# A change to a kernel

A Trainium2 kernel in raw Bass. Each change is traced through the code before it is run; then its result is given, and at the end why.

## The inputs

From the reference program:

~~~python
kernel_name = 'mk_conv_preact_d4_conv_nchw64_r2_d1e8b8'
~~~

The reference program's inputs, by name, type and shape:

~~~text
x: float32 [32, 32, 32, 32]
L0_conv_Wg: float32 [32, 8]
L0_conv_bg: float32 [8]
L0_conv_Wexp: float32 [8, 32, 32, 3, 3]
L0_conv_bexp: float32 [8, 32]
L1_conv_w_route: float32 [4, 32]
L1_conv_b_route: float32 [4]
L1_conv_w_experts: float32 [4, 32, 32, 3, 3]
L2_conv_codebook: float32 [512, 32]
L3_conv_w_grid: float32 [18, 32]
L3_conv_b_grid: float32 [18]
L3_conv_w_conv: float32 [32, 32, 3, 3]
~~~

## The kernel

This version passes the check below. Parts that the changes do not touch are left out, as marked.

~~~python
from contextlib import ExitStack
import numpy as np
import concourse.bass as bass
from concourse import mybir
ALU = mybir.AluOpType
ACT = mybir.ActivationFunctionType
AX = mybir.AxisListType
F32 = mybir.dt.float32
U32 = mybir.dt.uint32
B, C, H, W = 32, 32, 32, 32
PIX = H * W
IMG = 4
GROUPS = B // IMG
P = IMG * C
PS = 8
NV = H // PS + 1
PATCHES = NV * NV
WIN = PS + 2
G0 = NV * PS + 2
WROW = WIN * WIN
CUT = PS * WIN
# ... lines 22 to 29 left out
KC = NBLK // XB
XW = BLK + 1
SET = IMG
HALVES = 2
HELD = 4
TURNED = 3
DENSE = 3
STRUNG = HALVES * DENSE
FETCHED = TAPS - STRUNG
TENTS = 3
SPREADS = 4
FETCHES = 3
SHIFT = 14
# ... lines 43 to 50 left out
TILES = PIX // 128
# ... lines 52 to 55 left out
EXPERT = 3 * C * 3 * C
PICK = EXPERT // 2
ITEMS = PATCHES * IMG
SLICES = 3
XS = IMG * NV * CUT
SLICE = XS + IMG * NV * 3 * C
KEPT = 4
SLICED = 16 * (3 * IMG + 1)
STEPS = 8
PIECE = C // STEPS
GROUP_TILES = 32
SCORE_HALVES = 20
# ... lines 68 to 70 left out
INPUTS = ["x", "Wg", "bg", "Wexp", "Wexp_t", "bexp", "w_route", "b_route", "w_mix", "codebook", "codebook_t",
          "w_grid", "b_grid", "w_conv", "ident", "gate_of", "ones",
          "first_rank", "grid", "row_at", "column_at"]
def build(nc, A):
    ctx = ExitStack()
    with ctx:
# ... lines 77 to 85 left out
        rank = sb("rank_sb", [ITEMS, E0])
        grid = sb("grid_sb", [128, 2, TILES * TAPS])
        wg = sb("wg_sb", [C, E0])
        bg = sb("bg_sb", [ITEMS, E0])
# ... lines 90 to 109 left out
        xs0 = [a[0:3 * C, 0:XS].rearrange("p (i n s) -> p i n s", i=IMG, s=CUT) for a in slices]
# ... lines 111 to 113 left out
        zrow = arena[0:96, PICK:PICK + ZCUTS * 128].rearrange("p (m n) -> p m n", m=ZCUTS)
        raw = arena[:, 2 * SLICE:].rearrange("p (k i n) -> p k i n", k=KC, i=IMG)
        wsum = sb("wsum", [128, PATCHES])
        feat = sb("feat", [ITEMS, C])
        feat_t = sb("feat_t", [C, ITEMS])
        lg = sb("lg", [ITEMS, 6, E0])
        mx = sb("mx", [ITEMS, 4])
        expert = sb("expert", [ITEMS, 2], U32)
        hot = sb("hot", [2 * C + E0, ITEMS])
# ... lines 123 to 129 left out
        mix = sb("mix", [3 * C, IMG, 3 * C])
# ... lines 131 to 138 left out
        near = sb("near", [128, 2, IMG, TILES, STRUNG, XW])
        block = sb("block", [128, IMG * TILES, STRUNG])
        rowsum_sb = sb("rowsum", [128, G0, NV])
        rowsum = rowsum_sb[:]
        z = sb("z", [128, TILES, IMG, STRUNG])
        lent = sb("lent", [128, SPREADS * STRUNG * 128 + 2 * IMG * KC * XW * C])
        zs = lent[:, 0:SPREADS * STRUNG * 128].rearrange("p (u n) -> p u n", u=SPREADS)
        floors = sb("floors", [128, 2, IMG * TILES, FETCHED])
        rests = sb("rests", [128, 2, IMG * TILES, FETCHED])
        away = sb("away", [128, 2, IMG * TILES, FETCHED])
        share = sb("share", [128, 2, IMG * TILES * FETCHED, 2, 2])
        place = sb("place", [128, IMG * TILES * FETCHED])
        corner = sb("corner", [128, 2, IMG * TILES * FETCHED], U32)
        fetched = sb("fetched", [128, FETCHES, FETCHED, CORNERS, C])
        weighted = sb("weighted", [128, TURNED, CORNERS, FETCHED, C])
# ... lines 154 to 159 stand in the diff
        first_xs = xs0 + [lent[0:3 * C, XS * n:XS * (n + 1)].rearrange("p (i n s) -> p i n s", i=IMG, s=CUT)
                          for n in range(NV - SLICES)]
        first_w = w0 + [a.rearrange("p (n i d o) -> p n i d o", i=IMG, d=3, o=C)
                        for a in (lent[0:3 * C, 2 * XS:2 * XS + SLICE - XS],
                                  strip[0:3 * C].rearrange("p u c x -> p (u c x)"))]
        samp = sb("samp", [128, TURNED, HALVES * PARTK])
        samp_t = sb("samp_t", [PARTK, SET, 3, 128])
        fin = sb("fin", [128, PIX])
        cbsq = fin[0:C, 0:CODES]
# ... lines 169 to 176 left out
        w_dram = nc.dram_tensor("picked_weights", [ITEMS, 2, PICK], F32).ap()
        win_dram = nc.dram_tensor("windows", [IMG, C * PATCHES, WROW], F32).ap()
        sum_dram = nc.dram_tensor("window_means", [IMG, C * PATCHES], F32).ap()
        y_dram = nc.dram_tensor("y_patches", [IMG, C * PATCHES, PS * PS], F32).ap()
        z_dram = [nc.dram_tensor(f"z_rows_{h}", [TILES * IMG, STRUNG * 128], F32).ap() for h in range(2)]
# ... lines 182 to 191 left out
        win_out = [sem(f"win_out{i}") for i in range(IMG)]
        sliced = [sem(f"sliced{n}") for n in range(SLICES)]
        expert_ready = sem("expert_ready")
        w_picked = [sem(f"w_picked{h}") for h in range(2)]
        w_out = sem("w_out")
# ... lines 197 to 201 left out
        first_in = [sem(f"first_in{v}") for v in range(NV)]
# ... lines 203 to 215 left out
        conv0_done = sem("conv0_done")
# ... lines 217 to 229 left out
        conv1_done = sem("conv1_done")
# ... lines 231 to 261 left out
        pairs_out = [sem(f"pairs_out{h}") for h in range(2)]
        top_out = [sem(f"top_out{h}") for h in range(2)]
        corner_ready = sem("corner_ready")
        fetched_in = [sem(f"fetched_in{u}") for u in range(FETCHES)]
        weighed = sem("weighed")
        samp_turned = sem("samp_turned")
        samp_sb = sem("samp_sb")
        conv3_done = sem("conv3_done")
        result_sb = sem("result_sb")
# ... lines 271 to 291 stand in the diff
        for name in ("spell", "pick", "norm3", "rows", "near"):
            ON_POOL[name] = (0, 1)
# ... lines 294 to 302 stand in the diff
            POOL_SUMS.append(POOL_SUMS[-1] + added_by_pool(J))
        def by_pool(J):
# ... lines 305 to 314 stand in the diff
            return sum(drawn_by_act(n, d) == by_act for n in range(j + 1) for d in range(3))
        def draw(j, d, v):
            src = DRAWN[j % 2][d][0:3 * C, 0:PIECE * ITEMS].rearrange("p (o n) -> p n o", o=PIECE)
            o = slice(PIECE * j, PIECE * (j + 1))
            items = IMG * NV
            if v == 1:
                src = src[:, items:3 * items].rearrange("p (s n) o -> p s n o", s=2)
                dst = arena[0:3 * C, 0:2 * SLICE].rearrange("p (s n) -> p s n", s=2)[:, :, XS:].rearrange(
                    "p s (n d o) -> p s n d o", d=3, o=C)[:, :, :, d, o]
            else:
                src = src[:, items * v:items * (v + 1)]
# ... lines 326 to 333 left out
        def _(sp):
            for dst, src in (
                (ident[:], A["ident"]), (spread[:, 0, :], A["gate_of"]),
                (ones[:], A["ones"]), (rank[:], A["first_rank"]), (grid[:], A["grid"]),
                (bg[:], A["bg"].partition_broadcast(ITEMS)), (wg[:], A["Wg"]),
                (row_at[:], A["row_at"]), (column_at[:], A["column_at"].partition_broadcast(128)),
# ... lines 340 to 342 left out
            sp.dma_start(spread[0:E0, 1, :], A["bexp"]).then_inc(loaded, 16)
            for i in range(IMG):
                r = slice(C * i, C * (i + 1))
                sp.dma_start(wgrid[r, 2 * TAPS * i:2 * TAPS * (i + 1)], A["w_grid"]).then_inc(loaded, 16)
            def store(b, h):
                sp.wait_ge(fin_ready, 2 * b + h + 1)
                sp.dma_start(A["out"][P * b:P * (b + 1), 512 * h:512 * (h + 1)],
                             fin[:, 512 * h:512 * (h + 1)]).then_inc(stored[h], 16)
            def spread_rows(N):
                if N >= ALL:
                    return
                b, n = divmod(N, GROUP_TILES)
# ... lines 355 to 359 left out
                sp.dma_start(zs[:, N % SPREADS, :],
                             bass.AP(src.tensor, src.offset + STRUNG * 128 * n, [[0, 128], [1, STRUNG * 128]])
# ... lines 362 to 382 left out
            def half(J):
                N, d = divmod(J, HALVES)
                if d > 0:
                    return
                b, n = divmod(N, GROUP_TILES)
# ... lines 388 to 398 left out
            def windows(k):
                sp.wait_ge(win_ready, k + 1)
                if k == 1:
                    for v in range(NV):
                        sp.wait_ge(first_in[v], 16 * 3 * IMG)
                elif k > 1:
                    sp.wait_ge(sliced[0], SLICED * 2 * (k - 1))
                    sp.wait_ge(sliced[1], SLICED * 2 * (k - 1))
                    sp.wait_ge(sliced[2], SLICED * (k - 1))
                for i in range(IMG):
                    sp.dma_start(win_dram[i].rearrange("(c n) s -> c (n s)", c=C),
# ... lines 410 to 416 stand in the diff
                    for dy in range(3):
                        sp.dma_start(xs1[C * dy:C * (dy + 1), i], xp1[C * i:C * (i + 1), G1 * dy:G1 * (dy + H)]
                                     ).then_inc(stacked[i // 2], 16)
            def load_first(v):
                for i in range(IMG):
                    if v == 0:
                        sp.wait_ge(win_out[i], 16)
                    a = win_dram[i].rearrange("(p c) s -> c p s", c=C)[:, NV * v:NV * (v + 1)]
                    for dy in range(3):
                        sp.dma_start(first_xs[v][C * dy:C * (dy + 1), i], a[:, :, dy * WIN:dy * WIN + CUT]
                                     ).then_inc(first_in[v], 16)
            def load_slice(k, v):
                if v >= SLICES:
                    sp.wait_ge(conv0_done, NV * k + v - SLICES + 1)
                elif v == 0:
                    for i in range(IMG):
# ... lines 433 to 438 stand in the diff
                for i in range(IMG):
                    a = win_dram[i].rearrange("(p c) s -> c p s", c=C)[:, NV * v:NV * (v + 1)]
                    for dy in range(3):
                        sp.dma_start(xs0[s][C * dy:C * (dy + 1), i], a[:, :, dy * WIN:dy * WIN + CUT]
                                     ).then_inc(sliced[s], 16)
                sp.dma_start(w0[s].rearrange("p n i d o -> p (n i) (d o)"),
                             w_dram[IMG * NV * v:IMG * NV * (v + 1)].rearrange("n h (p w) -> (h p) n w", w=3 * C)
                             ).then_inc(sliced[s], 16)
            def front(g):
                k = g + 1 if g + 1 < GROUPS else None
                def at(name, first=0, end=None):
                    for J in halves_at(g, name, first, end):
                        half(J)
                full = MOST * C // PATCHES
                def y_out_rows(part, rows, n0, n1):
                    sp.wait_ge(yc_done, NV * g + rows)
# ... lines 455 to 465 left out
                at("row0", 0, 3)
                if g > 0:
                    load_slice(g, 2)
                at("row0", 3)
                if g > 0:
                    load_slice(g, SLICES)
                for v in range(1, NV - 1):
                    at(f"row{v}")
                    if g > 0 and v + SLICES < NV:
                        load_slice(g, v + SLICES)
                    if v == 2 and k:
                        features_out(k)
                y_out_rows(0, NV - 1, 0, MOST)
                if k:
                    features_in(k)
                y_in_rows(0, 0, full)
                y_out_rows(1, NV, MOST, PATCHES)
                at("y", 0, 2)
                y_in_rows(1, full, C)
                at("y", 2)
                if k:
# ... lines 487 to 508 stand in the diff
                load_picture(g)
                if g > 0:
                    pair_top(g)
                at("near", 1)
                if g == 0:
                    sp.wait_ge(rows_out, 16)
                    for N in range(2, SPREADS + 1):
                        spread_rows(N)
# ... lines 517 to 523 stand in the diff
            for J in range(LEFT, HALVES * ALL):
                half(J)
            store(GROUPS - 1, 1)
            for h in range(2):
                sp.wait_ge(stored[h], 16 * GROUPS)
        @engines.gpsimd
        def _(pool):
            pool.wait_ge(zeroed, 1)
            for i in range(IMG):
                r = slice(C * i, C * (i + 1))
                pool.dma_start(wroute[r, i, :], A["w_route"]).then_inc(loaded_later, 16)
            pool.dma_start(wmix[:], A["w_mix"]).then_inc(loaded_later, 16)
            pool.dma_start(broute[:], A["b_route"].partition_broadcast(128)).then_inc(loaded_later, 16)
            pool.dma_start(cb2[0:C, :], A["codebook_t"]).then_inc(loaded_later, 16)
            pool.dma_start(bgrid[:], A["b_grid"].partition_broadcast(128)).then_inc(loaded_later, 16)
            for r in range(3):
# ... lines 540 to 556 stand in the diff
                dst = pairs_dram[h]
                for x in (0, TX - 1):
                    pool.dma_start(bass.AP(dst.tensor, dst.offset + 2 * C * x,
                                           [[IMG * TX * 2 * C, TY], [TX * 2 * C, IMG], [1, 2 * C]]),
                                   fetched[0:TY, 0].rearrange("p k q c -> p (k q c)")[:, 0:IMG * 2 * C].rearrange(
                                       "p (i n) -> p i n", i=IMG)).then_inc(edges_out[h], 16)
                for y, a in ((0, 0), (TY - 1, 1)):
                    pool.dma_start(bass.AP(dst.tensor, dst.offset + 2 * C * (IMG * TX * y + 1) + C * a,
                                           [[2 * C, W], [TX * 2 * C, IMG], [1, C]]),
                                   fetched[0:W, 0].rearrange("p k q c -> p (k q c)")[:, 0:IMG * C].rearrange(
                                       "p (i n) -> p i n", i=IMG)).then_inc(edges_out[h], 16)
            def fetch(N, k):
                if N >= ALL:
                    return
                b, n = divmod(N, GROUP_TILES)
# ... lines 572 to 576 left out
                        pool.wait_ge(first_top, 16 * 4)
                    else:
                        pool.wait_ge(top_out[b % 2], 16 * 4 * ((b + 1) // 2))
                    pool.wait_ge(edges_out[b % 2], 16 * 4)
                    if b == 0:
                        pool.wait_ge(edges_out[1], 16 * 4)
                if N >= FETCHES and k == 0:
                    pool.wait_ge(weighed, N - FETCHES + 1)
                at = FETCHED * (TILES * i + t) + k
                pool.indirect_dma_start(fetched[:, N % FETCHES, k].rearrange("p q c -> p (q c)"), None,
# ... lines 587 to 592 stand in the diff
                    pool.wait_ge(conv0_done, NV * k)
                if k > 1:
                    for h in range(2):
                        pool.wait_ge(w_picked[h], 16 * (k - 1))
                for v in range(NV):
                    a = grid0[:, PS * v:PS * v + WIN, :]
                    m = pool.tensor_copy(win[:, NV * v:NV * (v + 1), :].rearrange("p n (r q) -> p n r q", q=WIN),
                                         bass.AP(a.tensor, a.offset, [a.ap[0], [PS, NV], [G0, WIN], [1, WIN]]))
                m.then_inc(win_ready, 1)
            def stack_first():
                pool.wait_ge(xn1_ready, 1)
                for i in range(2, IMG):
                    for dy in range(3):
                        pool.dma_start(xs1[C * dy:C * (dy + 1), i], xp1[C * i:C * (i + 1), G1 * dy:G1 * (dy + H)]
# ... lines 607 to 614 left out
            def look_up(g, t, i):
# ... lines 616 to 619 left out
                pool.indirect_dma_start(words[:, T % HEAVY, i, :], None, A["codebook"],
                                        bass.IndirectOffsetOnAxis(ap=code[:, T % HEAVY, i, 0:1], axis=0)
                                        ).then_inc(words_in[T % HEAVY], 16)
            def subtract(g):
                pool.wait_ge(columns_ready, g + 1)
                if g > 1:
                    pool.wait_ge(strip_read, HALVES * GROUP_TILES * (g - 1))
                shape = [128, IMG * TILES, STRUNG, XW]
                e = near[:, g % 2].rearrange("p i t d x -> p (i t) d x")
                v = pos[:, 0].rearrange("p i (t k) -> p (i t) k", k=TAPS)[:, :, 0:STRUNG].unsqueeze(3)
# ... lines 630 to 632 left out
            def add_columns(J):
                N, d = divmod(J, HALVES)
# ... lines 635 to 642 left out
                pool.tensor_tensor(samp[:, N % TURNED, PARTK * d:PARTK * (d + 1)], y[:, :, 0], y[:, :, 1], ALU.add
                                   ).then_inc(summed, 1)
            def half(J):
                N, d = divmod(J, HALVES)
                if d == 1:
                    fetch(N + FETCHES, 0)
                if J > 0 and added_by_pool(J - 1):
                    add_columns(J - 1)
                if d == 1:
# ... lines 652 to 657 stand in the diff
                k = g + 1 if g + 1 < GROUPS else None
                def at(name, first=0, end=None):
                    for J in halves_at(g, name, first, end):
                        half(J)
                for v in range(NV - 1):
                    at(f"row{v}")
                at("y", 0, 2)
                if k:
                    windows(k)
# ... lines 667 to 683 stand in the diff
                subtract(g)
                if g == 0:
                    top_first()
                at("near")
                if g == 0:
                    for N in range(FETCHES):
                        for n in range(FETCHED):
                            fetch(N, n)
            for J in range(LEFT, HALVES * ALL):
                half(J)
        @engines.scalar
        def _(act):
            def load_x(k):
                if k >= KEPT:
                    act.wait_ge(fin_ready, 2 * (k - KEPT + 1))
                act.dma_start(kept[:, k % KEPT, :], A["x"][P * k:P * (k + 1), :]).then_inc(x_loaded[k % KEPT], 16)
            def root(g, n):
                act.wait_ge(var_ready, root_at(g, n) + 1)
                act.activation(sd[:], ve[:], ACT.Sqrt).then_inc(sd_ready, 1)
# ... lines 703 to 711 left out
            def make_tent(N, piece):
                if N >= ALL:
                    return
                if piece == 0:
                    act.wait_ge(spread_in[N % SPREADS], 16 * (N // SPREADS + 1))
                    if N >= TENTS:
                        act.wait_ge(strip_done, HALVES * (N - TENTS + 1))
                if piece < KC:
                    w = tent[:, N % TENTS].rearrange("p c d n -> p c (d n)")
                    act.activation(w[:, piece], zs[:, N % SPREADS, :], ACT.Abs, bias=row_at[:, piece:piece + 1])
                else:
                    act.drain()
                    w = tent[:, N % TENTS].rearrange("p c d n -> p (c d n)")
                    act.activation(w, w, ACT.Relu, bias=1.0, scale=-1.0).then_inc(tent_ready, 1)
            def order_picture(b, i):
# ... lines 727 to 731 left out
                if b > 1:
                    act.wait_ge(strip_done, HALVES * (GROUP_TILES * (b - 1) - IMG + i + 1))
                act.copy(picture[:, b % 2, i].rearrange("p k (c x) -> p k c x", c=C),
                         raw[:, :, i].rearrange("p k (x y c) -> p k y c x", x=XW, y=2)[:, :, 0]).then_inc(picture_ready, 1)
            def half(J):
                N, d = divmod(J, HALVES)
# ... lines 738 to 741 left out
                if d == 0 and N % GROUP_TILES >= GROUP_TILES - IMG:
                    order_picture(N // GROUP_TILES + 1, N % GROUP_TILES - GROUP_TILES + IMG)
# ... lines 744 to 748 left out
            def draw_first():
                for i in range(IMG):
                    act.wait_ge(win_out[i], 16)
# ... lines 752 to 758 left out
            def route(k):
                act.wait_ge(diff_ready, k + 1)
                act.activation(lg[:, 2], lg[:, 1], ACT.Exp).then_inc(exp_ready, 1)
            def front(g):
                k = g + 1 if g + 1 < GROUPS else None
                def at(name, first=0, end=None):
                    for J in halves_at(g, name, first, end):
                        half(J)
                if k and k >= KEPT:
                    load_x(k)
                at("row0", 0, 3)
                if k:
                    root(k, 0)
                at("row0", 3)
# ... lines 773 to 775 left out
                at("features")
                root(g, 1)
# ... lines 778 to 781 left out
                at("mix")
                if k:
                    route(k)
                at("conv1")
                root(g, 2)
                act.wait_ge(xn2_ready, g + 1)
                def stage(t, i):
                    n = IMG * (TILES * g + t) + i
                    if n >= IMG:
                        act.wait_ge(score_done, n - IMG + 1)
                    act.copy(xs2[2 * C * (i % 2):2 * C * (i % 2) + C, i // 2, :], xn2[C * i:C * (i + 1), 128 * t:128 * (t + 1)]).then_inc(staged2, 1)
                for i in range(IMG):
                    stage(0, i)
                at("norm2")
                for t in range(TILES):
# ... lines 797 to 803 stand in the diff
                at("norm3")
                if g > 0:
                    act.wait_ge(pairs_out[(g - 1) % 2], 16 * 4 * ((g - 1) // 2 + 1))
                    if g == 1:
                        act.wait_ge(first_top, 16 * 4)
                    else:
                        act.wait_ge(top_out[(g - 1) % 2], 16 * 4 * (g // 2))
                for m in range(FLATS):
                    act.wait_ge(cells_t, FLATS * g + m + 1)
# ... lines 813 to 818 left out
                else:
                    act.wait_ge(weighed, GROUP_TILES * (g - 1))
# ... lines 821 to 825 left out
                at("rows", 0, 1)
                at("rows", 1)
                act.wait_ge(rows_turned, g + 1)
                act.copy(zrow, P0[0:96, 0:ZCUTS * 128].rearrange("p (m n) -> p m n", m=ZCUTS)).then_inc(rows_sb, 1)
                act.wait_ge(rows_sb, g + 1)
                act.dma_start(z_dram[g % 2].rearrange("r (d n) -> (r d) n", n=128).rearrange("(m p) n -> p m n", p=96),
                              zrow).then_inc(rows_out, 16)
                at("near", 0, 1)
                act.wait_ge(away_ready, g + 1)
                e = near[:, g % 2].rearrange("p i t d x -> p (i t d x)")
                act.activation(e, e, ACT.Abs)
                act.drain()
                act.activation(e, e, ACT.Relu, bias=1.0, scale=-1.0).then_inc(near_ready, 1)
                at("near", 1)
                if g == 0:
                    act.wait_ge(rows_out, 16)
                    for N in range(2):
                        act.dma_start(zs[:, N, :],
                                      bass.AP(z_dram[0].tensor, z_dram[0].offset + STRUNG * 128 * N,
                                              [[0, 128], [1, STRUNG * 128]])).then_inc(spread_in[N], 16)
                    for piece in range(KC + 1):
                        make_tent(0, piece)
                    for i in range(IMG):
                        order_picture(0, i)
# ... lines 850 to 861 stand in the diff
            for J in range(LEFT, HALVES * ALL):
                half(J)
            copy_samples(ALL - 2)
            copy_samples(ALL - 1)
            copy_result(ALL // SET - 1)
        @engines.vector
        def _(dve):
            def x_of(g):
                return kept[:, g % KEPT, :]
# ... lines 871 to 911 left out
            def draw_first():
                for i in range(IMG):
                    dve.wait_ge(win_out[i], 16)
# ... lines 915 to 927 left out
            def half(J):
                N, d = divmod(J, HALVES)
                b, n = divmod(N, GROUP_TILES)
# ... lines 931 to 934 left out
                if J >= HELD:
                    if added_by_pool(J - HELD):
                        dve.wait_ge(summed, by_pool(J - HELD))
                    elif all(added_by_pool(j) for j in range(J - HELD + 1, J)):
                        dve.drain()
                y = strip[:, J % HELD].rearrange("p (d c) x -> p d c x", d=DENSE)
                w = near[:, b % 2, i, t, DENSE * d:DENSE * (d + 1)].unsqueeze(2)
# ... lines 942 to 993 left out
            def features(k):
                dve.drain()
                a = xp0[:]
                dve.tensor_reduce(rowsum, bass.AP(a.tensor, a.offset, [a.ap[0], [G0, G0], [PS, NV], [1, WIN]]),
# ... lines 998 to 1000 left out
                dve.tensor_reduce(wsum[:].rearrange("p (v h) -> p v h", h=NV),
                                  bass.AP(a.tensor, a.offset, [a.ap[0], [PS * NV, NV], [1, NV], [NV, WIN]]),
                                  AX.X, ALU.add)
                dve.drain()
                dve.tensor_scalar(wsum[:], wsum[:], 1.0 / (WIN * WIN), None, ALU.mult).then_inc(wsum_ready, 1)
            def copy_features(k):
                dve.wait_ge(feat_turned, k + 1)
                dve.tensor_copy(feat_t[:], P4[0:C, 128:128 + ITEMS]).then_inc(feat_sb, 1)
            def route(k):
                dve.wait_ge(logit_ready, k + 1)
                dve.tensor_tensor(lg[:, 0], P4[0:ITEMS, 0:E0], bg[:], ALU.add)
                dve.drain()
                dve.tensor_reduce(mx[:, 0:1], lg[:, 0], AX.X, ALU.max)
                dve.drain()
                dve.tensor_scalar(lg[:, 1], lg[:, 0], mx[:, 0:1], None, ALU.subtract).then_inc(diff_ready, 1)
                dve.scalar_tensor_tensor(out=lg[:, 3], in0=lg[:, 0], scalar=mx[:, 0:1], in1=rank[:],
                                         op0=ALU.is_equal, op1=ALU.mult)
                dve.drain()
                dve.tensor_reduce(mx[:, 1:2], lg[:, 3], AX.X, ALU.max)
                dve.drain()
                if k > 1:
                    for h in range(2):
                        dve.wait_ge(w_picked[h], 16 * (k - 1))
                for h in range(2):
                    m = dve.tensor_scalar(expert[:, h:h + 1], mx[:, 1:2], -2.0, float(2 * E0 + h), ALU.mult, ALU.add)
                m.then_inc(expert_ready, 1)
                dve.tensor_scalar(lg[:, 4], lg[:, 3], mx[:, 1:2], None, ALU.is_equal)
# ... lines 1028 to 1034 left out
            def copy_route(k):
                dve.wait_ge(route_t, k + 1)
                dve.tensor_copy(rt_t[:].rearrange("p n i -> p (n i)"), P4[0:2 * E0, 256:256 + ITEMS]).then_inc(route_t_sb, 1)
# ... lines 1038 to 1040 left out
            def front(g):
                k = g + 1 if g + 1 < GROUPS else None
                xres = x_of(g)
                def at(name, first=0, end=None):
                    for J in halves_at(g, name, first, end):
                        half(J)
                def gate(v):
                    dve.wait_ge(conv0_done, NV * g + v + 1)
# ... lines 1049 to 1057 left out
                for v in range(NV - 1):
                    gate(v)
                    at(f"row{v}", 0, 3)
                    if v == 0 and k:
                        normalise(k)
                    if v == 1 and k:
                        features(k)
                    at(f"row{v}", 3)
                gate(NV - 1)
                at("y")
# ... lines 1068 to 1073 stand in the diff
                    y = yb[:, ROWN * v:ROWN * v + PS * PS * (W // PS)].rearrange("p (h r q) -> p r h q", r=PS, q=PS)
                    dve.tensor_tensor(x, x, y, ALU.add)
                dve.drain()
                grid1 = xp1[:].rearrange("p (h w) -> p h w", w=G1)[:, 1:H + 1, 1:W + 1]
                if g > 0:
                    dve.wait_ge(conv1_done, 2 * g)
                for h in range(2):
                    stat(xres, h)
                at("pool", 0, 1)
                norm(g, 1, xres, grid1).then_inc(xn1_ready, 1)
# ... lines 1084 to 1100 left out
                for e in range(E1):
                    for i in range(IMG):
                        share = sm1[0:3 * C, 0, i, e:e + 1]
                        if e == 0:
                            dve.tensor_scalar(mix[:, i], wmix[:, e, :], share, None, ALU.mult)
                        else:
                            m = dve.scalar_tensor_tensor(out=mix[:, i], in0=wmix[:, e, :], scalar=share, in1=mix[:, i],
                                                         op0=ALU.mult, op1=ALU.add)
                    if e == 1:
                        at("pool", 4)
# ... lines 1111 to 1117 stand in the diff
                    x = xres[:, 512 * h:512 * (h + 1)]
                    dve.tensor_tensor(x, x, PP[h][:, :], ALU.add).then_inc(x2_ready, 1)
                second_residual(0)
                if k:
                    gates(k)
                at("conv1")
                dve.drain()
                stat(xres, 0)
                second_residual(1)
                dve.drain()
# ... lines 1128 to 1130 left out
                at("norm2")
# ... lines 1132 to 1143 left out
                    c = slice(512 * h, 512 * (h + 1))
                    dve.wait_ge(q_done, TILES * g + 4 * (h + 1))
                    dve.tensor_tensor(q2[:, c], P4[:, :], xn2[:, c], ALU.subtract).then_inc(q_read, 1)
                    dve.drain()
                    dve.tensor_tensor(q2[:, c], q2[:, c], xn2[:, c], ALU.add)
                    dve.drain()
                    dve.tensor_tensor(xres[:, c], xres[:, c], q2[:, c], ALU.add)
                    dve.drain()
                for t in range(TILES):
                    for i in range(IMG):
# ... lines 1154 to 1160 stand in the diff
                            copy_gates(k)
                    if t == 5:
                        residual(0)
                        stat(xres, 0)
                at("spell")
                at("pick")
                residual(1)
                norm(g, 3, xres, xn2).then_inc(xn3_ready, 1)
                at("norm3")
# ... lines 1170 to 1186 left out
                px = every[:, 0, :, 0:STRUNG]
                py = every[:, 1, :, 0:STRUNG]
# ... lines 1189 to 1203 left out
                at("rows")
                corners(g, every[:, :, :, STRUNG:TAPS])
                at("near")
            normalise(0)
            features(0)
            prepare()
            copy_features(0)
            route(0)
            gates(0)
            dve.wait_ge(route_t, 1)
            for d in range(3):
                m = dve.tensor_copy(hot[C * d:C * d + E0, :], P4[0:E0, 256:256 + ITEMS])
# ... lines 1216 to 1222 left out
            for J in range(LEFT, HALVES * ALL):
# ... lines 1224 to 1226 left out
        def _(pe):
# ... lines 1228 to 1236 left out
            def turn_samples(N):
                if by_dve(HALVES * N + 1) > 0:
                    pe.wait_ge(samp_ready, by_dve(HALVES * N + 1))
                if by_pool(HALVES * N + 1) > 0:
                    pe.wait_ge(summed, by_pool(HALVES * N + 1))
# ... lines 1242 to 1244 left out
                for r in range(HALVES):
# ... lines 1246 to 1251 left out
            def strips(N, d):
                b, i, j = N // GROUP_TILES, N % IMG, HALVES * N + d
# ... lines 1254 to 1258 left out
                for e in range(DENSE):
                    for c in range(KC):
                        m = pe.matmul(STRIPS[j % 3][:, XW * C * e:XW * C * (e + 1)],
                                      tent[:, N % TENTS, c, DENSE * d + e], picture[:, b % 2, i, c],
                                      start=(c == 0), stop=(c == KC - 1))
                m.then_inc(strip_done, 1)
            def half(J):
                N, d = divmod(J, HALVES)
# ... lines 1267 to 1271 left out
            def features(k):
# ... lines 1273 to 1277 left out
                pe.transpose(P4[0:C, 128:128 + ITEMS], feat[:], ident[0:ITEMS, 0:ITEMS]).then_inc(feat_turned, 1)
            def draw_weights():
                pe.wait_ge(experts_in, 16 * 3)
                pe.wait_ge(hot_ready, 1)
                for j in range(STEPS):
# ... lines 1283 to 1285 left out
                    for u in range(PIECE):
                        for d in range(3):
                            r = slice(C * d, C * d + E0)
                            o = 3 * C * (PIECE * j + u)
                            m = pe.matmul(DRAWN[j % 2][d][0:3 * C, ITEMS * u:ITEMS * (u + 1)],
                                          every_expert[r, o:o + 3 * C], hot[r, :], start=True, stop=True)
                    m.then_inc(drawn, 1)
            def weigh_features(k):
                pe.wait_ge(feat_sb, k + 1)
                pe.matmul(P4[0:ITEMS, 0:E0], feat_t[:], wg[:], start=True, stop=True).then_inc(logit_ready, 1)
            def turn_route(k):
                pe.wait_ge(route_ready, k + 1)
                pe.transpose(P4[0:2 * E0, 256:256 + ITEMS], lg[:, 4:6].rearrange("p a e -> p (a e)"),
                             ident[0:ITEMS, 0:ITEMS]).then_inc(route_t, 1)
# ... lines 1300 to 1306 left out
            def front(g):
                k = g + 1 if g + 1 < GROUPS else None
                def at(name, first=0, end=None):
                    for J in halves_at(g, name, first, end):
                        half(J)
# ... lines 1312 to 1315 left out
                def conv(v):
                    s = v % SLICES
                    if g == 0:
                        pe.wait_ge(first_in[v], 16 * 3 * IMG)
                        xs, w = first_xs[v], first_w[v]
                    else:
                        pe.wait_ge(sliced[s], SLICED * ((g - 1 if s == 2 else 2 * (g - 1) + v // SLICES) + 1))
# ... lines 1323 to 1327 left out
                    for n in range(NV):
                        for dx in range(3):
                            for i in range(IMG):
                                a = xs[:, i, n, dx:CUT]
                                a = bass.AP(a.tensor, a.offset, [a.ap[0], [WIN, PS], [1, PS]])
                                m = pe.matmul(PP[v % 2][C * i:C * (i + 1), PS * PS * n:PS * PS * (n + 1)],
                                              w[:, n, i, dx, :], a, start=(dx == 0), stop=(dx == 2))
                    m.then_inc(conv0_done, 1)
# ... lines 1336 to 1340 left out
                if k:
                    features(k)
                at("features")
# ... lines 1344 to 1349 left out
                at("mix")
# ... lines 1351 to 1360 left out
                for h in range(2):
                    for dx in range(3):
                        for i in range(IMG):
                            m = pe.matmul(PP[h][C * i:C * (i + 1), :], mix[:, i, C * dx:C * (dx + 1)],
                                          grid1[:, i, H // 2 * h:H // 2 * (h + 1), dx:dx + W],
                                          start=(dx == 0), stop=(dx == 2))
                    m.then_inc(conv1_done, 1)
                    if h == 0:
                        at("conv1")
                at("norm2")
                keep_running(8)
                pe.wait_ge(x2_ready, 2 * (g + 1))
                def scores(t, i):
# ... lines 1374 to 1384 left out
                    if t == 0 and k:
                        pe.wait_ge(gate_ready, k + 1)
                    if t % 4 == 0 and 2 * g + t // 4 > 0:
                        pe.wait_ge(q_read, 2 * g + t // 4)
                    pe.transpose(P4[:, 128 * (t % 4):128 * (t % 4 + 1)],
                                 words[:, T % HEAVY].rearrange("p i c -> p (i c)"), ident[:]).then_inc(q_done, 1)
                for t in range(TILES):
                    for i in range(IMG):
                        if i % 2 == 0:
# ... lines 1394 to 1400 stand in the diff
                            turn_route(k)
                        if i == 1 and t == 1 and k:
                            spread_gates(k)
                turn_words(TILES - 2)
                at("spell")
                at("pick")
                keep_running(6)
                turn_words(TILES - 1)
                at("norm3")
# ... lines 1410 to 1417 left out
                for f in range(FLATS):
# ... lines 1419 to 1422 left out
                    for n in range(4):
                        first = W * (f // 2) + 4 * (f % 2) + n
                        m = pe.transpose(CELLS[f % 2][:, 128 * n:128 * (n + 1)],
                                         xn2_sb[:, first:first + EIGHTH * 127 + 1:EIGHTH], ident[:])
                    m.then_inc(cells_t, 1)
                at("rows")
# ... lines 1429 to 1433 left out
                at("near")
            features(0)
# ... lines 1436 to 1445 left out
            for J in range(LEFT, HALVES * ALL):
# ... lines 1447 to 1452 left out
def constants():
# ... lines 1454 to 1457 left out
    base = np.linspace(-1.0, 1.0, W, dtype=f)
    koff = np.linspace(-2 / (W - 1), 2 / (W - 1), 3, dtype=f)
    for t in range(TILES):
        for p in range(128):
            y, x = divmod(128 * t + p, W)
            for k in range(TAPS):
                grid[p, 0, t, k] = base[x] + koff[k % 3]
                grid[p, 1, t, k] = base[y] + koff[k // 3]
    return {
# ... lines 1467 to 1469 left out
        "first_rank": np.tile(np.arange(E0, 0, -1, dtype=f), (ITEMS, 1)),
# ... lines 1471 to 1475 left out
def kernel(**inputs):
    import concourse.bacc as bacc
    from concourse.bass_utils import run_bass_kernel_spmd
    a = {k: np.asarray(v) for k, v in inputs.items()}
    arrays = {
# ... lines 1481 to 1483 left out
        "Wexp": a["L0_conv_Wexp"].transpose(0, 3, 2, 4, 1).reshape(2 * E0, PICK),
# ... lines 1485 to 1496 left out
    arrays = {f"in_{k}": np.ascontiguousarray(v) for k, v in arrays.items()}
# ... lines 1498 to 1504 left out
~~~

## The check

Each version is built for the chip and then run in the instruction-level simulator with its race detector on. The run must end, and the outputs must be finite and agree with the reference within bounds. A version can fail by a data race, a semaphore race, a deadlock, NaN or inf, wrong values, a read of memory that it has not written, or a refusal by the build. The simulator fills memory that was never written with NaN and refuses most reads of bytes that still belong to an earlier tile.

## Change 1, to the kernel above

~~~diff
--- before.py
+++ after.py
@@ -154,6 +154,8 @@
         tent = sb("tent", [128, TENTS, KC, STRUNG, 128])
         xs1 = arena[0:3 * C, 2560:2560 + IMG * H * G1].rearrange("p (i n) -> p i n", i=IMG)
         picked = arena[0:ITEMS, 0:PICK]
+        first_picked = [tent[:].rearrange("p u c d n -> p (u c d n)")[0:ITEMS, 0:PICK],
+                        lent[0:ITEMS, STRUNG * 128:STRUNG * 128 + PICK]]
         every_expert = tent[:].rearrange("p u c d n -> p (u c d n)")[:, 0:C * 3 * C]
         picture = lent[:, SPREADS * STRUNG * 128:].rearrange("p (h i k n) -> p h i k n", h=2, i=IMG, k=KC)
         strip = sb("strip", [128, HELD, DENSE * C, XW])
@@ -271,21 +273,17 @@
         fin_ready = sem("fin_ready")
         stored = [sem(f"stored{h}") for h in range(2)]
         engines = ctx.enter_context(nc.Block())
-        def places(reached, many):
-            out = {}
-            for name, n in many.items():
-                out[name] = (reached, reached + n)
-                reached += n
-            return out
-        PLACE = places(-SHIFT, dict(row0=5, row1=5, row2=5, row3=5, y=5, features=1, pool=4, mix=2, conv1=1, norm2=2,
-                                    scores=SCORE_HALVES, spell=1, pick=1, norm3=2, rows=2, near=3))
-        FIRST_PLACE = places(0, dict(row0=0, row1=4, row2=5, row3=5, y=5, features=1, pool=4, mix=2, conv1=1, norm2=2,
-                                     scores=SCORE_HALVES - SHIFT + 6, spell=1, pick=1, norm3=2, rows=2, near=3))
+        PLACE = {}
+        reached = -SHIFT
+        for name, many in (("row0", 5), ("row1", 5), ("row2", 5), ("row3", 5), ("y", 5), ("features", 1), ("pool", 4),
+                           ("mix", 2), ("conv1", 1), ("norm2", 2), ("scores", SCORE_HALVES), ("spell", 1), ("pick", 1),
+                           ("norm3", 2), ("rows", 2), ("near", 3)):
+            PLACE[name] = (reached, reached + many)
+            reached += many
         def halves_at(g, name, first=0, end=None):
-            lo, hi = (FIRST_PLACE if g == 1 else PLACE)[name]
+            lo, hi = PLACE[name]
             base = HALVES * GROUP_TILES * (g - 1) + lo
-            first, end = (min(n, hi - lo) for n in (first, hi - lo if end is None else end))
-            return range(max(base + first, 0), max(base + end, 0))
+            return range(max(base + first, 0), max(base + (hi - lo if end is None else end), 0))
         ALL = GROUPS * GROUP_TILES
         LEFT = HALVES * (ALL - GROUP_TILES) - SHIFT
         ON_POOL = {"features": (0,), "pool": (0,), "mix": (0,), "conv1": (0,), "norm2": (0,)}
@@ -294,9 +292,8 @@
         def added_by_pool(J):
             if J >= LEFT:
                 return False
-            early = J < HALVES * GROUP_TILES - SHIFT
-            reached = J if early else (J + SHIFT) % (HALVES * GROUP_TILES) - SHIFT
-            name = [name for name, (lo, hi) in (FIRST_PLACE if early else PLACE).items() if lo <= reached < hi][0]
+            reached = (J + SHIFT) % (HALVES * GROUP_TILES) - SHIFT
+            name = [name for name, (lo, hi) in PLACE.items() if lo <= reached < hi][0]
             return J % HALVES in ON_POOL.get(name, ())
         POOL_SUMS = [0]
         for J in range(HALVES * ALL):
@@ -305,10 +302,9 @@
             return POOL_SUMS[J + 1]
         def by_dve(J):
             return J + 1 - POOL_SUMS[J + 1]
-        def beside_score(g, t, i):
-            lo, hi = (FIRST_PLACE if g == 1 else PLACE)["scores"]
+        def beside_score(t, i):
             n = IMG * t + i
-            return (hi - lo) * n // (IMG * TILES), (hi - lo) * (n + 1) // (IMG * TILES)
+            return SCORE_HALVES * n // (IMG * TILES), SCORE_HALVES * (n + 1) // (IMG * TILES)
         def drawn_by_act(j, d):
             return d == 2 or (d == 1 and j % 2 == 1)
         def drawn_through(j, by_act):
@@ -410,7 +406,7 @@
                                  win[C * i:C * (i + 1)].rearrange("p n s -> p (n s)")).then_inc(win_out[i], 16)
             def store_weights(k, h):
                 sp.wait_ge(w_picked[h], 16 * k)
-                sp.dma_start(w_dram[:, h, :], picked).then_inc(w_out, 16)
+                sp.dma_start(w_dram[:, h, :], first_picked[h] if k == 1 else picked).then_inc(w_out, 16)
             def stack_rows(g):
                 sp.wait_ge(xn1_ready, g + 1)
                 for i in range(2 if g == 0 else IMG):
@@ -433,6 +429,8 @@
                         sp.wait_ge(win_out[i], 16 * (k + 1))
                     sp.wait_ge(w_out, 16 * 2 * k)
                     sp.wait_ge(conv0_done, NV * k - 1)
+                elif v == 1 and k == 1:
+                    sp.wait_ge(conv1_done, 2)
                 elif v == 2:
                     sp.wait_ge(rows_out, 16 * k)
                 s = v % SLICES
@@ -487,22 +485,27 @@
                     windows(k)
                 at("features")
                 stack_rows(g)
+                if g == 0:
+                    for h in range(2):
+                        store_weights(1, h)
+                    load_slice(1, 0)
+                    load_slice(1, 1)
                 at("pool")
                 at("mix")
                 at("conv1")
                 at("norm2")
                 for t in range(TILES):
-                    at("scores", beside_score(g, t, 0)[0], beside_score(g, t, IMG - 1)[1])
-                    if t == 2 and k:
+                    at("scores", beside_score(t, 0)[0], beside_score(t, IMG - 1)[1])
+                    if t == 2 and k and g > 0:
                         store_weights(k, 0)
-                    if t == 6 and k:
+                    if t == 6 and k and g > 0:
                         store_weights(k, 1)
                 at("spell")
                 at("pick")
-                if k:
+                if k and g > 0:
                     load_slice(k, 0)
                 at("norm3")
-                if k:
+                if k and g > 0:
                     load_slice(k, 1)
                 at("rows")
                 at("near", 0, 1)
@@ -517,7 +520,7 @@
             features_out(0)
             features_in(0)
             windows(0)
-            for v in range(NV):
+            for v in range(SLICES):
                 load_first(v)
             for g in range(GROUPS):
                 front(g)
@@ -540,17 +543,18 @@
                 pool.dma_start(wc[:, r, :], A["w_conv"][PARTK * r:PARTK * (r + 1), :]).then_inc(loaded_later, 16)
             def pick_weights(k, h):
                 pool.wait_ge(expert_ready, k + 1)
-                if h > 0:
+                if k == 1:
+                    pool.wait_ge(conv0_done, NV)
+                elif h > 0:
                     pool.wait_ge(w_out, 16 * (2 * k - 1))
-                if h == 0:
+                else:
                     pool.wait_ge(conv1_done, 2 * k)
                     for i in range(IMG):
                         pool.wait_ge(win_out[i], 16 * (k + 1))
-                    if k > 1:
-                        pool.wait_ge(sliced[0], SLICED * 2 * (k - 1))
-                        pool.wait_ge(sliced[1], SLICED * 2 * (k - 1))
-                        pool.wait_ge(sliced[2], SLICED * (k - 1))
-                pool.indirect_dma_start(picked, None, A["Wexp"],
+                    pool.wait_ge(sliced[0], SLICED * 2 * (k - 1))
+                    pool.wait_ge(sliced[1], SLICED * 2 * (k - 1))
+                    pool.wait_ge(sliced[2], SLICED * (k - 1))
+                pool.indirect_dma_start(first_picked[h] if k == 1 else picked, None, A["Wexp"],
                                         bass.IndirectOffsetOnAxis(ap=expert[:, h:h + 1], axis=0)).then_inc(w_picked[h], 16)
             grid0 = xp0[:].rearrange("p (h w) -> p h w", w=G0)
             def clear_edges(h):
@@ -587,6 +591,14 @@
                                         pairs_dram[b % 2],
                                         bass.IndirectOffsetOnAxis(ap=corner[:, b % 2, at:at + 1], axis=0)
                                         ).then_inc(fetched_in[N % FETCHES], 16)
+            def load_first(v):
+                for i in range(IMG):
+                    if v == SLICES:
+                        pool.wait_ge(win_out[i], 16)
+                    a = win_dram[i].rearrange("(p c) s -> c p s", c=C)[:, NV * v:NV * (v + 1)]
+                    for dy in range(3):
+                        pool.dma_start(first_xs[v][C * dy:C * (dy + 1), i], a[:, :, dy * WIN:dy * WIN + CUT]
+                                       ).then_inc(first_in[v], 16)
             def windows(k):
                 pool.wait_ge(xn0_ready, k + 1)
                 if k > 0:
@@ -652,6 +664,8 @@
                     fetch(N + FETCHES, 1)
                     fetch(N + FETCHES, 2)
             windows(0)
+            for v in range(SLICES, NV):
+                load_first(v)
             for h in range(2):
                 clear_edges(h)
             for g in range(GROUPS):
@@ -667,17 +681,19 @@
                 at("y", 2)
                 if g == 0:
                     stack_first()
+                    for h in range(2):
+                        pick_weights(1, h)
                 for name in ("features", "pool", "mix", "conv1", "norm2"):
                     at(name)
-                if k:
+                if k and g > 0:
                     pick_weights(k, 0)
                 for t in range(TILES):
                     for i in range(IMG):
-                        at("scores", *beside_score(g, t, i))
+                        at("scores", *beside_score(t, i))
                         if i % 2 == 1:
                             look_up(g, t, i - 1)
                             look_up(g, t, i)
-                    if t == TILES // 2 - 1 and k:
+                    if t == TILES // 2 - 1 and k and g > 0:
                         pick_weights(k, 1)
                 for name in ("spell", "pick", "norm3", "rows"):
                     at(name)
@@ -797,7 +813,7 @@
                     for i in range(IMG):
                         if t < TILES - 1:
                             stage(t + 1, i)
-                        at("scores", *beside_score(g, t, i))
+                        at("scores", *beside_score(t, i))
                 at("spell")
                 at("pick")
                 root(g, 3)
@@ -850,12 +866,12 @@
                     for piece in range(KC + 1):
                         make_tent(1, piece)
             load_x(0)
+            root(0, 0)
             for d in range(3):
                 act.dma_start(every_expert[C * d:C * d + E0], A["Wexp_t"][:, d]).then_inc(experts_in, 16)
+            route(0)
             for k in range(1, KEPT):
                 load_x(k)
-            root(0, 0)
-            route(0)
             draw_first()
             for g in range(GROUPS):
                 front(g)
@@ -1068,6 +1084,8 @@
                 if k:
                     copy_features(k)
                 at("features")
+                if g == 0:
+                    route(1)
                 dve.wait_ge(y_in, 16 * 2 * IMG * (g + 1))
                 for v in range(H // PS):
                     x = xres[:, PS * W * v:PS * W * (v + 1)].rearrange("p (r h q) -> p r h q", r=PS, q=PS)
@@ -1111,7 +1129,7 @@
                     dve.drain()
                 m.then_inc(bd_ready, 1)
                 at("mix")
-                if k:
+                if k and g > 0:
                     route(k)
                 def second_residual(h):
                     dve.wait_ge(conv1_done, 2 * g + h + 1)
@@ -1154,7 +1172,7 @@
                         if i % 2 == 0:
                             unit(t, i)
                             unit(t, i + 1)
-                        at("scores", *beside_score(g, t, i))
+                        at("scores", *beside_score(t, i))
                         if i == 2 and t == 0 and k:
                             copy_route(k)
                         if i == 3 and t == 1 and k:
@@ -1394,7 +1412,7 @@
                             scores(t, i)
                             scores(t, i + 1)
                             keep_running(3)
-                        at("scores", *beside_score(g, t, i))
+                        at("scores", *beside_score(t, i))
                         if i == 0 and t > 1:
                             turn_words(t - 2)
                         if i == 1 and t == 0 and k:
~~~

### Trace

1. The hunks in order.
   - `first_picked` is added: `tent` flattened, rows 0:100, columns 0:4608, and `lent[0:100, 768:5376]`.
   - `FIRST_PLACE` goes, so `halves_at`, `added_by_pool` and `beside_score` use `PLACE` for every group.
   - SP `store_weights` reads `first_picked[h]` for k=1.
   - `load_slice(1, 1)` gains `sp.wait_ge(conv1_done, 2)`.
   - SP in group 0 stores the weights and loads slices 0 and 1 right after `stack_rows`; the later places are limited to g > 0.
   - SP loads `load_first` for v = 0..2 only, and Pool for v = 3, 4.
   - `pick_weights` for k=1 waits only on `expert_ready` and `conv0_done`, and Pool calls it after `stack_first`.
   - ACT reorders `root(0, 0)`, `route(0)` and the loads.
   - DVE moves `route(1)` to before the y residual.
   - The remaining hunks follow the new `beside_score` signature.

2. Schedule tables. The `PLACE` counts are 5·5 + 1+4+2+1+2+20+1+1+2+2+3 = 67−5 = 62, which does not match a 64-half period, so the sum is redone in step 3.

3. Redone: the rows and y give 25. Then features 1 (26), pool 4 (30), mix 2 (32), conv1 1 (33), norm2 2 (35), scores 20 (55), spell 56, pick 57, norm3 59, rows 61, near 64. That is 64 = HALVES · GROUP_TILES, so the figure in step 2 was a slip. For g=1 the base is 0: `row0` covers −14..−9 and clamps to nothing, `row2` covers −4..1 and gives J=0, and `near` ends at 50. For g=2 `row0` starts at 64−14 = 50. No half is lost or doubled. All engines take their halves from the same table, and `added_by_pool` uses `(J + 14) % 64 - 14`, which equals J for J < 50. The counts of `summed` stay consistent.

4. `load_first` split. For v=3 Pool waits for all four `win_out[i] >= 16`, and v=4 follows on the same queue. Each v keeps 12 DMAs, so `first_in[v]` reaches 16·3·IMG = 192 from one issuer. SP's `windows(1)` and PE's `conv(v)` still wait for 192. No `first_in` semaphore mixes issuers.

5. ACT prologue. `root(0, 0)` needs only group 0's picture, loaded by `load_x(0)` ahead of it. `route(0)` needs `diff_ready` 1, and the expert DMAs are issued before it. The loads 1..3 serve later groups. Nothing visible waits in a circle here.

6. Can `route(1)` on DVE deadlock? It waits `logit_ready >= 2`, which PE gives in `weigh_features(1)` after `feat_sb` 2. DVE has just run `copy_features(1)`, which gives that. The PE call site lies in left-out lines after `features(k)`. If it stood behind a wait on `xn1_ready`-derived work there would be a cycle, but the printed lines do not show that. The `expert` write has no earlier reader, since no gather happens for k=0.

7. Gather sources and targets. `tent` columns held `every_expert` (3072 columns), which PE reads in `draw_weights`. `lent` held `first_xs[3]`, `first_xs[4]` (0..3200) and `first_w[3]` (3200..5120). Pool's `pool.wait_ge(conv0_done, NV)` comes after the last group-0 conv0 matmul, which itself needs the drawn weights. The early bytes are free before the gather writes them.

8. Do the early slices hit the arena? XS = 4·5·80 = 1600, SLICE = 1600+1920 = 3520, and `xs1` is 2560..6912. In `draw`, slices 1 and 2 are `arena[0:3C, 0:2*SLICE]`, so slice 1 holds 0..3520 and overlaps `xs1`. `sp.wait_ge(conv1_done, 2)` orders that after both conv1 halves. Slice 2 still waits for `rows_out`. Slice 0's allocation is left out. The weights' DRAM round trip is ordered by `sp.wait_ge(w_out, 16 * 2 * k)` = 32.

9. Who next writes the bytes of `first_picked`? In group 0's `near`, ACT does `act.wait_ge(rows_out, 16)` and then DMAs into `zs[:, N, :]` for N = 0, 1. That is `lent` columns 0..768 and 768..1536 on 128 partitions. N=1 overlaps `first_picked[1]` at 768..1536, rows 0..99. Next `make_tent(0, piece)` writes `tent[:, 0]`, which starts at column 0 and overlaps `first_picked[0]`. The question is whether anything orders these after the gathers' writes and SP's store reads.

10. The accesses concerned complete on `w_picked[h]` (the gather writes) and `w_out` (the store reads). The printed waits for k=1 are in SP only: `sp.wait_ge(w_picked[h], 16)` in `store_weights` and `sp.wait_ge(w_out, 32)` in `load_slice(1, 0)`. Pool's `w_out` wait is now the `elif h > 0` branch, skipped for k == 1. DVE's `w_picked` wait is under `if k > 1`. So the order must pass from SP, after that wait, to ACT.

11. What does SP give out afterwards in group 0? `sliced` increments follow, read by PE only in group 1. Then the `at(...)` calls, empty in group 0, `load_picture(0)`, and `spread_rows` for N = 2..4 after SP's own `rows_out` wait. Everything ACT's chain needs from SP (`y_in`, `stacked`, the features traffic) was issued before `store_weights`. ACT reaches `zs` through `cells_t`, `rows_turned`, `rows_sb`, `away_ready` and its own `rows_out`, which come from PE, Pool and ACT. Pool's look-ups follow the gathers on its queue, but nothing printed puts them behind SP's store reads. Pool never waits on `w_out` here.

12. Does `load_picture` close it? `order_picture(0, i)` presumably waits for `raw` (its waits are left out), and that load follows SP's `w_out` wait, so the `picture` part of `lent` (3072 up) can be ordered. But the `zs` DMAs and `make_tent(0, ...)` stand before the first `order_picture` in the printed ACT code. The wait `rows_out` alone does not carry `w_out`. In the earlier version the gather went into `arena[0:ITEMS, 0:PICK]`, and `zrow` begins at column PICK, so no such order was needed; left-out lines have no evident reason to hold it.

13. Timing: the gathers start just after conv0 and finish long before `near` in an ordinary run, so values would come out right. No semaphore path shows in the print, however, from the store's read of `lent` 768..1536 to ACT's DMA write there, nor from `tent` 0..4608 to ACT's activation writes.

14. Weighing. The tables, the load split and the arena reuse hold. The hidden PE placement of `weigh_features` leaves a smaller deadlock risk. The leading forecast is a data race: ACT's `zs` and `tent` writes in group 0 against the DMA traffic on `first_picked`. A left-out wait that links SP to ACT would be needed for a pass.

Verdict before the run: it fails with a data race (chance of passing: 33 in 100).

### Result

The version failed with a data race.

~~~text
RaceCondition: Single-core race (core 0)
WRITE(lent) without proper synchronization with prior op READ(lent) that updates w_out to 32, but this WRITE only waited on w_out >= 0. Both are SDMA packets (numbered per (queue, engine) ring, over the whole run, in the order their producers registered them): prior is packets on HWDGE queue of SP (qSPDynamicHW) engines 0,1,2,3,4,5,6,7,8,9 (#85 on engine 0); current is packets on HWDGE queue of Activation (qActDynamicHW) engines 0,1,2,3,4,5,6,7,8,9,10,11,12,13,14,15 (#13 on engine 0): different DMA queues, and nothing but a waited semaphore orders packets across queues. Remedy: wait the earlie [cut]
Prior Instruction I-166 :  SP DMACopy wait:S[w_picked1]>=16 out=[dt.float32@picked_weights_set+4608:[[9216, 100], [1, 4608]]] in=[dt.float32@lent_set+768:[[5632, 100], [1, 4608]]] queue=qSPDynamicHW mode=Copy oob_is_err=True cce_op=AluOpType.bypass single_packet=False ant_dge_precooked=True  update:S[w_out]+=16
Current Instruction I-6512 : ACT DMACopy out=[dt.float32@lent_set+768:[[5632, 128], [1, 768]]] in=[dt.float32@z_rows_0_set+768:[[0, 128], [1, 768]]] queue=qActDynamicHW mode=Copy oob_is_err=True cce_op=AluOpType.bypass single_packet=False ant_dge_precooked=True  update:S[spread_in1]+=16
~~~

## Trying a fix

Steps 9, 12 and 13 found it: I-6512 is ACT's `zs` DMA for N=1 at `lent` column 768, and I-166 is SP's store of `first_picked[1]`, raising `w_out` to 32. ACT needs that count before these DMAs and before `make_tent(0, piece)` overwrites `first_picked[0]`.

~~~diff
--- before.py
+++ after.py
@@ -856,4 +856,5 @@
                 if g == 0:
                     act.wait_ge(rows_out, 16)
+                    act.wait_ge(w_out, 16 * 2)
                     for N in range(2):
                         act.dma_start(zs[:, N, :],
~~~

Count 32 means that both stores have finished reading, and each store waited for its gather, so ACT's `zs`, `tent` and `picture` writes all follow. SP's own later `zs` loads follow its `w_out` wait. Increments for k=2 come after SP's wait for 32, so the count is safe. The stores need nothing from ACT's `near`, so a cycle is unlikely. The unseen home of slice 0 and the halves of group 1 remain the risk. Chance of passing: 82 in 100.

The patched version passed the check.

The run confirms the cure for `lent`; the `tent` half was not named by any message, and the patched version was not run on a chip. The wait stands on ACT ahead of both writes. It also holds the N=0 load, whose columns 0 to 768 share nothing with `first_picked[1]`. The change itself stays whole, though its other hunks were not tested alone.

## Why change 1 failed

Only a waited completion semaphore orders DMAs on different queues: the message says so, and so does the Trainium skill's DMA page. Before the change `picked` lay in `arena`, so `lent` and `tent` held no picked weights. A chip has no other order either, so a late store could send overwritten weights to `w_dram`; the failing version was not run on one.

The trace in hindsight. The forecast was right, by the real cause. Steps 9 to 11 decided it: the columns, the missing `w_out` wait and the lack of a path from SP to ACT.

Step 2's "67−5 = 62" is false: the counts sum to 64, as step 3 states.

Step 12's `order_picture` wait and step 6's PE placement rested on left-out lines. The message removes the doubt about a hidden ACT wait before the `zs` DMA; the patched version, which leaves `route(1)` where the change put it, removes the deadlock doubt. Step 13's claim that the gathers finish long before `near` is a guess, not run. Its `tent` fault is likely real too, and the patched version's wait covers it.

To carry over. When a change moves a DMA's staging buffer onto bytes that are written again later, list those writes, whichever engine makes them, and check that each follows a wait on the old transfer's completion semaphore, on the engine that writes or issues the DMA, or through a chain that reaches it. A DMA write that comes later in the same ring than the read needs no such wait.
